# A change to a kernel

A Trainium2 kernel in raw Bass. Each change is traced through the code before it is run; then its result is given, and at the end why.

## The inputs

From the reference program:

~~~python
kernel_name = 'mk_xattn_ffn_d1_seqx_r4_91c804'
~~~

The reference program's inputs, by name, type and shape:

~~~text
x: float32 [4, 1024, 256]
ctx_1024: float32 [4, 77, 256]
mask_SxS2_ik0: int32 [1024, 77]
L0_xattn_Wq: float32 [256, 256]
L0_xattn_bq: float32 [256]
L0_xattn_Wk: float32 [256, 256]
L0_xattn_bk: float32 [256]
L0_xattn_Wv: float32 [256, 256]
L0_xattn_bv: float32 [256]
L0_xattn_Wo: float32 [256, 256]
L0_xattn_bo: float32 [256]
L0_ffn_gate_weight: float32 [32, 256]
L0_ffn_e_score_correction_bias: float32 [32]
L0_ffn_experts_gate_up: float32 [32, 256, 256]
L0_ffn_experts_down: float32 [32, 256, 128]
L0_ffn_shared_gate_w: float32 [256, 256]
L0_ffn_shared_up_w: float32 [256, 256]
L0_ffn_shared_down_w: float32 [256, 256]
~~~

## The kernel

This version passes the check below. Parts that the changes do not touch are left out, as marked.

~~~python
import concourse.bass as bass
from concourse import mybir
from contextlib import ExitStack
import itertools
import numpy as np
B, S, D = 4, 1024, 256
C, H, DH = 77, 16, 16
E, I, TOPK = 32, 128, 6
NG, GS, TOPG = 8, 4, 4
SI = 256
P = 128
KT = D // P
NT = B * S // P
SB = S // P
ROUTE_SCALE = 2.5
EPS = 1e-5
HC = H * C
NCH = -(-HC // P)
PV = DH + 1
HCOLS = 4 * C
MASKED = -float(2 ** 60)
REGION = B * S + P
SHARE = B * S // P
TAKEN, FIRST_TAKEN = -3.0e38, 3.0e38
ROWS = P + E * REGION
NTB = -(-((B * S * TOPK + E * (P - 1)) // P) // 16) * 16
RX = 12
# ... lines 28 to 34 stand in the diff
WORK = 13056
TS = 8
NPL = (NT - TS) // 2
CLEARS = TOPK * NT - (NT - 4)
NX = NT - TS
def chunk_head(c):
    return min(P * c // C, H - 3)
CONST = {}
def _const_layout():
    at = 0
    for name, n in (("ident", P), ("submask", 2), ("vmask", NCH * 3), ("half_neg", E), ("ones", P),
                    ("iota", E), ("regcol", 2), ("third", 3), ("tri", P), ("rep", HCOLS),
                    ("shares", E), ("step", 2 * NT + 2)):
        CONST[name] = (at, at + n)
        at += n
    return at
NCONST = _const_layout()
NFIRST = CONST["iota"][0]
def constants():
    c = np.zeros((P, NCONST + NTB), np.float32)
# ... lines 55 to 68 left out
    c[:, NCONST:] = np.arange(NTB)[None] + 1
# ... lines 70 to 72 left out
    put("ones", 1.0)
    put("rep", p == np.arange(HCOLS)[None] % C)
    put("shares", np.where(p < (REGION - P * SHARE) // SHARE, 2 * SHARE, SHARE) * np.arange(E)[None]
        + np.where(p < P // (2 * SHARE), 2 * SHARE, 0))
# ... lines 77 to 82 left out
def build(nc, x, mask, wq, wk, wv, wo, bqk, bvo, ctx_t, gate_w, gate_b, egu, edn, sgu, sdn, const_in, ids_in, out):
    fp32, bf16, i32, u32 = mybir.dt.float32, mybir.dt.bfloat16, mybir.dt.int32, mybir.dt.uint32
    ALU, ACT, AX = mybir.AluOpType, mybir.ActivationFunctionType, mybir.AxisListType
    rows = nc.dram_tensor("rows", (ROWS, D), fp32, kind="Internal").ap()
    yrows = nc.dram_tensor("yrows", (NTB * P, D), fp32, kind="Internal").ap()
    tabd = nc.dram_tensor("tabd", (5, E, NT), fp32, kind="Internal").ap()
    with ExitStack() as ctx:
        def sb(name, shape, dt=fp32):
            return ctx.enter_context(nc.sbuf_tensor(name, shape, dt))
        S_ = {}
        def sem(name):
            S_[name] = ctx.enter_context(nc.semaphore(name))
            return S_[name]
# ... lines 96 to 112 left out
        work = sb("work", [P, WORK])
# ... lines 114 to 124 left out
        gtop = sb("gtop", [P, 8])
        gleft = sb("gleft", [P, NG + 8 - TOPG])
        masked = sb("masked", [P, E + 8 - TOPK])
        etop = sb("etop", [P, 8])
        eleft = sb("eleft", [P, E + 8 - TOPK])
        sel = sb("sel", [P, NT, E], bf16)
        selcum = sb("selcum", [P, E], bf16)
        wsel = sb("wsel", [P, NT, E])
        wnorm = sb("wnorm", [P, 3, NT])
        place = sb("place", [P, E, NT])
        stepb = sb("stepb", [P, 2 * NT + 2], bf16)
        regionb = sb("regionb", [P, E], bf16)
# ... lines 137 to 143 stand in the diff
            v = base[:, at:at + n]
            names = "abcd"[:len(shape) - 1]
            if len(shape) > 2:
                v = v.rearrange("p (%s) -> p %s" % (" ".join(names), " ".join(names)),
                                **{k: d for k, d in zip(names[1:], shape[2:])})
            return v, at + n
        wk_sb, at = carve(wdn, 0, [P, KT, D])
        wv_sb, at = carve(wdn, at, [P, KT, D])
        ctxT, at = carve(wdn, at, [P, KT, B * C])
        vrows, at = carve(wdn, at, [P, B, D])
        bv_row, at = carve(wdn, at, [P, D])
        gb_row, at = carve(wdn, at, [P, E])
        bo_f, at = carve(wdn, at, [P, D])
        bo_r, at = carve(wdn, at, [P, D])
        bo_s, at = carve(wdn, at, [P, D])
        assert at <= E * D
        maskw = wgu[:, 0:S].bitcast(i32)
        bo_p = wgu[:, S:S + 3 * P]
        x1w = wdn[:, (E - NX) * D:]
        at = 0
        for shape in ([P, 2, D],) * 6 + ([P, 2, NCH * P], [P, NCH, P], [P, 4, D], [P, KT, D], [P, KT, D], [P, KT, E],
                      [P, 2, B, 2 * C], [P, B, NCH, 3, PV], [P, S // 2], [P, HCOLS // 2]):
            v_, at = carve(work, at, shape)
# ... lines 167 to 169 left out
        jrow = spare1.rearrange("p a d -> p (a d)")[:, 0:NTB]
        hold = spare1.rearrange("p a d -> p (a d)")[:, NTB:2 * D]
# ... lines 172 to 185 left out
        xe, at = carve(work, 0, [P, RX, D])
        xeT, at = carve(work, at, [P, 2, 2 * D])
        act, at = carve(work, at, [P, 2, 2 * I])
        hid, at = carve(work, at, [P, 2, 2 * I])
        eqk, at = carve(work, at, [P, TOPK, E])
        wst0, at = carve(work, at, [P, 2, 2 * KT * I])
        slotw, at = carve(work, at, [P, 2, 8])
        outb, at = carve(work, at, [P, 3, D])
        wst1a, at = carve(work, at, [P, 2 * KT * I])
        spare = work[:, at:at + 304]
        assert at <= 12 * 256 + 2 * NCH * P + NCH * P + 4 * D
        yg, yg_end = carve(work, 12 * 256 + 3 * NCH * P + 4 * D, [P, RG, D])
        bcA = yg[:, 0:4, :].rearrange("p a (e t) -> p (a e) t", t=NT)
        bcB = yg[:, 4:8, :].rearrange("p a (e t) -> p (a e) t", t=NT)
        ye, at = carve(work, yg_end, [P, YP, 2 * D])
        wst1b, at = carve(work, at, [P, 2 * KT * I])
        assert at <= WORK
        wst = [[wst0[:, 0, :], wst0[:, 1, :]], [wst1a, wst1b]]
        oh, at = carve(work, 12 * 256, [P, E * NT // P, NTB])
        begun, at = carve(work, at, [P, NT + 1])
        begun_i, at = carve(work, at, [P, NT + 1])
        fresh, at = carve(work, at, [P, NT])
        tab, at = carve(work, at, [P, 6 * NT])
        moved, at = carve(work, at, [P, 2 * NT + 2])
        slot, at = carve(work, at, [P, 2 * NT])
        odd, at = carve(work, at, [P, NT])
        odd_i, at = carve(work, at, [P, NT])
# ... lines 213 to 219 stand in the diff
        sc_ps = ctx.enter_context(nc.psum_tensor("sc_ps", [P, 4, 512], fp32))
        xT_ps = bank[1][:, 0:D].rearrange("p (k n) -> p k n", k=KT)
        q_ps = bank[1][:, 0:D]
        pT_ps = [bank[3], bank[2], bank[0]]
        pv_ps = bank[3][:, 0:H * PV]
        oT_ps = bank[0][:, 0:D]
        y_ps = bank[0][:, 0:D]
        x2T_ps = bank[2][:, 0:D].rearrange("p (k n) -> p k n", k=KT)
        lg_ps = bank[2][:, 0:E]
        rk_ps = bank[1][:, 0:E]
        gate_ps = sc_ps[:, 0, 0:SI]
        up_ps = sc_ps[:, 0, SI:2 * SI]
        dn_ps = sc_ps[:, 1, 0:D]
# ... lines 233 to 238 stand in the diff
        for name in ("ld_const ld_k ld_v ld_q ld_o ld_egu ld_edn ld_mask k_ps kbd_ready v_ps vrows vchunk_ps vbd_ready "
                     "top_ends bo_parts mask_ready repb_ready pad_ready probs_zero wg_free stats1_ready "
                     "gap mean1_ready norm1_ready tmp_ready var1_ready rstd1_ready "
                     "xn xT_ps xnT q_ps qT scores score_max0 score_max1 score_sub0 score_sub probs pT_ps0 pT_ps1 pT_ps2 pT0 pT1 pT2 pv o_rcp o "
                     "oT_ps oT y_ps x1 stats2 mv2 var2 rstd2 xn2 x2T_ps xn2T logits gate_exp "
                     "gate_add score sfc group expert sel rank place dest selcum "
                     "cum_ps fresh pos_ps sch tab tab_st tab_ld bc_ld named sch_ps table yaddr dest2 "
                     "ld_s up_ps th hidt dn_ps sbase ldn base wnorm "
                     "xeT_ps xeT gu_ps act hid laid0 laid1 ye_ps ye slotw part").split():
            sem(name)
        ld_x = [sem(f"ld_x{i}") for i in range(SB)]
        scat = [sem(f"scat{i}") for i in range(4)]
        pads_st = sem("pads_st")
        ld_xe = [sem(f"ld_xe{i}") for i in range(RX)]
        y_st = [sem(f"y_st{i}") for i in range(YP)]
        ld_y = [sem(f"ld_y{i}") for i in range(RG)]
        out_sts = [sem(f"out_st{i}") for i in range(3)]
        def need(eng, name, t, per=1):
            eng.wait_ge(S_[name], (t + 1) * per)
        def freed(eng, name, t, ring, per=1):
            if isinstance(t, int) and t < ring:
                return
            eng.wait_ge(S_[name], (t - (ring - 1)) * per)
        def stored(eng, m, s):
            if s:
                eng.wait_ge(scat[m], s * 16 * TOPK)
        def read_out(eng, name, t, ahead):
            n = t + ahead + 1
            if not isinstance(n, int):
                eng.wait_ge(S_[name], n)
            elif n > 0:
                eng.wait_ge(S_[name], min(n, NT))
        def const(name):
            lo, hi = CONST[name]
            return cst[:, lo:hi]
# ... lines 274 to 280 left out
                step(tile)
        def at_tile(tile, lag, stage):
            got = tile(lag)
            if got is not None:
                stage(*got)
        def over_pairs(step):
            for n in range(-1, NPR + 2):
                def tile(lag, n=n):
                    i = n - lag
                    return (i, i % UB, i // UB) if 0 <= i < NPR else None
                step(tile, n)
        def load_table(engine, row, j, n, top):
            _, got = nc.values_load_multi_w_load_instructions(
# ... lines 294 to 299 stand in the diff
        def _(sp):
            for k in range(KT):
                sp.dma_start(ctxT[:, k, :].rearrange("p (b c) -> p b c", b=B),
                             ctx_t[:, k * P:(k + 1) * P, :].rearrange("b p c -> p b c")).then_inc(S_["ld_k"], 16)
            sp.dma_start(cst[:, 0:NFIRST], const_in[:, 0:NFIRST]).then_inc(S_["ld_const"], 16)
            for s in range(SB):
                sp.dma_start(store[:, s * B * D:(s + 1) * B * D].rearrange("p (b d) -> p b d", b=B),
                             x[:, s * P:(s + 1) * P, :].rearrange("b p d -> p b d")).then_inc(ld_x[s], 16)
                if s == 0:
                    sp.dma_start(cst[:, NFIRST:NCONST], const_in[:, NFIRST:NCONST]).then_inc(S_["ld_mask"], 16)
                    sp.dma_start(maskw[0:C, :], mask).then_inc(S_["ld_mask"], 16)
            sp.dma_start(jrow, const_in[:, NCONST:NCONST + NTB]).then_inc(S_["ld_s"], 16)
            need(sp, "pad_ready", 0)
            sp.dma_start(wsgu[:, :, :], sgu.rearrange("(k p) n -> p k n", p=P)).then_inc(S_["ld_s"], 16)
            sp.dma_start(wsdn[:, :, :], sdn.rearrange("(k p) n -> p k n", p=P)).then_inc(S_["ld_s"], 16)
            def ld_down(e0):
                sp.dma_start(wdn[:, e0 * D:(e0 + 4) * D].rearrange("p (e n) -> p e n", e=4),
                             edn[e0:e0 + 4].rearrange("e p n -> p e n")).then_inc(S_["ld_edn"], 16)
            def ld_experts(t, m, s):
                need(sp, "x1", t)
                if t == 0:
                    need(sp, "wg_free", 0)
                if t < E // 2:
                    e0 = 2 * t
                    sp.dma_start(wgu[:, e0 * 512:(e0 + 2) * 512].rearrange("p (e k n) -> p e k n", e=2, k=KT),
                                 egu[e0:e0 + 2].rearrange("e (k p) n -> p e k n", p=P)).then_inc(S_["ld_egu"], 16)
                elif t == E // 2 + (E - NX) // 4:
                    need(sp, "sbase", TS - 1)
                    ld_down(E - B)
                elif t < E // 2 + (E - NX) // 4:
                    if t == E // 2:
                        sp.wait_ge(S_["kbd_ready"], 2)
                        need(sp, "vbd_ready", 0, B + NCH)
                        sp.wait_ge(S_["bo_parts"], 9)
                    ld_down(4 * t - 2 * E)
            ahead = rows[0:E * REGION, :].rearrange("(e r) d -> r e d", r=REGION)
            def st_pads(t, m, s):
                if t >= NT - E // 4:
                    e0 = 4 * (t - NT + E // 4)
                    sp.dma_start(ahead[0:P, e0:e0 + 4, :],
                                 padrow[:, :].unsqueeze(1).broadcast_to([P, 4, D])).then_inc(pads_st, 16)
            def step(tile):
                at_tile(tile, 0, ld_experts)
                at_tile(tile, 0, st_pads)
            over_tiles(step)
            def ld_behind(i):
                need(sp, "base", 2 * i + 1)
                ld_down(E - NX + 4 * i)
            ld_behind(0)
            need(sp, "tab", 0)
            sp.dma_start(tabd.rearrange("q e t -> e q t"),
                         tab[0:E, NT:6 * NT].rearrange("e (q t) -> e q t", q=5)).then_inc(S_["tab_st"], 16)
            need(sp, "tab_st", 0, 16)
            sp.dma_start(pc[:, :, :], tabd[0:2].rearrange("q e t -> q (e t)").rearrange("q (p c) -> p q c", p=P)
                         ).then_inc(S_["tab_ld"], 16)
            for i in range(1, (NPL - 4) // 2):
                ld_behind(i)
            sp.wait_ge(S_["table"], 2)
            sp.wait_ge(pads_st, 16 * E // 4)
            for one in scat:
                sp.wait_ge(one, 16 * TOPK * NT // 4)
            sp.wait_ge(S_["gap"], CLEARS)
            starts = {}
            def ld_tile(j):
                if j % UB == 0:
                    for i, r in enumerate(load_table(mybir.EngineType.SP, 2, j, UB, ROWS - P)):
                        starts[j + i] = r
                if j >= RX:
                    need(sp, "xeT_ps", (j - RX) // 2)
                sp.dma_start(xe[:, j % RX, :], rows[bass.ds(starts.pop(j), P), :]).then_inc(ld_xe[j % RX], 16)
            def st_rows(i):
                need(sp, "ye", i)
                if i >= YP:
                    sp.wait_ge(y_st[i % YP], 16 * (i // YP))
                sp.dma_start(yrows[2 * i * P:2 * (i + 1) * P, :].rearrange("(p w) d -> p (w d)", w=2),
                             ye[:, i % YP, :]).then_inc(y_st[i % YP], 16)
            def st_out(t):
                need(sp, "part", t, TOPK)
                b, s = t % B, t // B
                sp.dma_start(out[b, s * P:(s + 1) * P, :], outb[:, t % 3, :]).then_inc(out_sts[t % 3], 16)
            def ld_bc(q, to):
                sp.dma_start(to.rearrange("p e t -> p (e t)"), tabd[q:q + 1].rearrange("q e t -> q (e t)").broadcast_to([P, E * NT])
# ... lines 382 to 387 left out
            need(sp, "base", NPL - 1)
            ld_bc(2, bcA)
            ld_bc(4, bcB)
            for n in range(OUT0 + NT * TOPK // 2):
                if n == 3:
                    need(sp, "yaddr", 1)
                    ld_bc(3, bcB)
                if n < NPR:
                    st_rows(n)
                    for j in (2 * n + RX, 2 * n + RX + 1):
                        if j < NTB:
# ... lines 399 to 402 left out
            for i in range(3):
                sp.wait_ge(out_sts[i], 16 * len(range(i, NT, 3)))
        @block.gpsimd
        def _(pool):
            pool.memset(padrow[:, :], 0.0).then_inc(S_["pad_ready"], 1)
# ... lines 408 to 412 left out
            def inverse_part(i):
                mine = slice(PARTS[i], PARTS[i + 1])
                need(pool, "var1_ready", i)
                pool.tensor_tensor(rstd1[:, mine], tmp1[:, 0, mine], const("half_neg")[:, 0:PARTS[i + 1] - PARTS[i]],
# ... lines 417 to 439 left out
            def inverse_std(t0, t1):
                def stage(t, m, s):
                    if not t0 <= t < t1:
                        return
                    need(pool, "var2", t)
                    freed(pool, "xn2", t, 2)
                    pool.tensor_tensor(rstd2[:, m % 2:m % 2 + 1], var2[:, m % 2:m % 2 + 1], const("half_neg")[:, 0:1],
                                       ALU.pow).then_inc(S_["rstd2"], 1)
                return stage
            def step(tile):
                at_tile(tile, 3, scatter(0))
                at_tile(tile, 0, inverse_std(NT - 2, NT))
                at_tile(tile, 3, scatter(1))
# ... lines 453 to 469 stand in the diff
                        gap(spare)
                    pool.indirect_dma_start(yg[:, g % RG, :], None, yrows[0:2 * n * P, :],
# ... lines 472 to 477 stand in the diff
        def _(a):
            a.dma_start(wk_sb[:, :, :], wk.rearrange("(k p) n -> p k n", p=P)).then_inc(S_["ld_k"], 16)
            a.dma_start(bias_qk[:, :], bqk).then_inc(S_["ld_k"], 16)
            a.dma_start(wv_sb[:, :, :], wv.rearrange("(k p) n -> p k n", p=P)).then_inc(S_["ld_v"], 16)
            a.dma_start(bv_row[0:1, :], bvo[0:1, :]).then_inc(S_["ld_v"], 16)
            a.dma_start(wq_sb[:, :, :], wq.rearrange("(k p) n -> p k n", p=P)).then_inc(S_["ld_q"], 16)
            for i in range(3):
                a.dma_start(bo_f[i:i + 1, :], bvo[1:2, :]).then_inc(S_["ld_o"], 16)
            for dst, src in ((wo_sb, wo), (wg_sb, gate_w)):
                a.dma_start(dst[:, :, :], src.rearrange("(k p) n -> p k n", p=P)).then_inc(S_["ld_o"], 16)
            a.dma_start(gbias[:, :], gate_b.rearrange("(a n) -> a n", a=1).broadcast_to([P, E])).then_inc(S_["ld_o"], 16)
            def ev_v(pair):
                def stage(t, m, s):
                    if t == 0:
                        need(a, "v_ps", 2 * pair + 1)
                        a.activation(vrows[0:C, 2 * pair:2 * pair + 2, :].rearrange("p b d -> p (b d)"),
                                     bank[2 + pair][0:C, :], ACT.Copy).then_inc(S_["vrows"], 1)
# ... lines 495 to 512 left out
            def exps(t, m, s):
                need(a, "score_sub", t)
                a.activation(probs[:, m % 2, 0:HC], probs[:, m % 2, 0:HC], ACT.Exp,
                             scale=float(DH) ** -0.5).then_inc(S_["probs"], 1)
# ... lines 517 to 525 left out
                need(a, "oT_ps", t)
                freed(a, "y_ps", t, 2)
                a.activation(oT[:, m % 2, :], oT_ps, ACT.Copy).then_inc(S_["oT"], 1)
            def ev_x2T(t, m, s):
                need(a, "x2T_ps", t)
                a.activation(store[:, t * D:(t + 1) * D].rearrange("p (k n) -> p k n", k=KT), x2T_ps,
                             ACT.Copy).then_inc(S_["xn2T"], 1)
            def half_tanh(t, m, s):
                need(a, "up_ps", t)
                a.activation(store[:, t * D:(t + 1) * D], gate_ps, ACT.Tanh, scale=0.5).then_inc(S_["th"], 1)
            def gate_exp(t, m, s):
                need(a, "logits", t)
                freed(a, "gate_add", t, 2)
# ... lines 539 to 548 stand in the diff
                at_tile(tile, -1, ev_xT)
                at_tile(tile, -1, ev_v(0))
                at_tile(tile, -1, ev_v(1))
                at_tile(tile, 2, ev_oT)
                at_tile(tile, 1, ev_pT(0))
            over_tiles(step)
            for one in scat:
                a.wait_ge(one, 16 * TOPK * NT // 4)
            a.wait_ge(S_["ld_egu"], 16 * (E // 2))
            a.wait_ge(S_["table"], 2)
            def ev_xeT(i, m, q):
                need(a, "xeT_ps", i)
# ... lines 561 to 568 left out
            def lay_weights(i, m, q):
                if m == 0:
                    for w, e in enumerate(load_table(mybir.EngineType.Activation, 0, 2 * i, 2 * UB, E - 1)):
# ... lines 572 to 577 left out
            def ev_ye(i, m, q):
# ... lines 579 to 581 left out
                if i >= YP:
                    a.wait_ge(y_st[i % YP], 16 * (i // YP))
                a.activation(ye[:, i % YP, :], ps8[6 + m % 2], ACT.Copy).then_inc(S_["ye"], 1)
# ... lines 585 to 591 left out
        def _(pe):
            mm = nc.tensor.matmul
            ident = const("ident")
            pe.wait_ge(S_["ld_k"], 64)
            for h in range(2):
                for k in range(KT):
                    last = mm(ps8[4 + h][:, 0:B * C], wk_sb[:, k, h * P:(h + 1) * P], ctxT[:, k, :],
                              start=k == 0, stop=k == KT - 1)
            last.then_inc(S_["k_ps"], 1)
            ones_row = const("ones")[0:1, :]
            pe.wait_ge(S_["ld_const"], 16)
            def v_row(b):
                to = bank[2 + b // 2][0:C, b % 2 * D:(b % 2 + 1) * D]
                for k in range(KT):
                    mm(to, ctxT[:, k, b * C:(b + 1) * C], wv_sb[:, k, :], start=k == 0, stop=False)
                mm(to, ones_row[:, 0:C], bv_row[0:1, :], start=False, stop=True).then_inc(S_["v_ps"], 1)
# ... lines 608 to 613 left out
            def v_chunks(c0, c1):
                def stage(t, m, s):
# ... lines 616 to 619 left out
                    for c in range(c0, c1):
# ... lines 621 to 623 left out
                        mm(vchunk[c].rearrange("p (b n) -> p b n", b=B), const("rep")[0:C, off:off + P],
# ... lines 625 to 636 left out
            def q_proj(t, m, s):
# ... lines 638 to 641 left out
                for h in range(2):
                    for k in range(KT):
                        last = mm(q_ps[:, h * P:(h + 1) * P], wq_sb[:, k, h * P:(h + 1) * P],
                                  xnT[:, m % 2, k * P:(k + 1) * P], start=k == 0, stop=k == KT - 1)
                last.then_inc(S_["q_ps"], 1)
            def qk(t, m, s):
# ... lines 648 to 657 left out
                for r in range(4):
                    mm(sc_ps[:, r, 0:HCOLS], maskb[:, bass.ds(s * P, P)], repb[:, :], start=True, stop=False,
                       skip_group_check=True)
                for h in range(2):
                    for r in range(4):
                        last = mm(sc_ps[:, r, h * 2 * C:(h + 1) * 2 * C],
# ... lines 664 to 687 left out
            def pv(f):
                def stage(t, m, s):
# ... lines 690 to 692 left out
                    for c in range(4 * f, min(4 * f + 4, NCH)):
                        n0 = chunk_head(c) * PV
                        last = mm(pv_ps[:, n0:n0 + 3 * PV], pT[:, c, :], vbd[:, m, c, :, :].rearrange("p a b -> p (a b)"),
# ... lines 696 to 706 left out
            def o_proj(t, m, s):
# ... lines 708 to 712 left out
                for k in range(KT):
                    mm(y_ps, oT[:, m % 2, k * P:(k + 1) * P], wo_sb[:, k, :], start=k == 0, stop=False)
                mm(y_ps, onesb[0:3, :], bo3[:, :], start=False, stop=True).then_inc(S_["y_ps"], 1)
# ... lines 716 to 723 left out
            def gate(t, m, s):
                need(pe, "xn2T", t)
                read_out(pe, "xn2T", t, 0)
                for k in range(KT):
                    last = mm(lg_ps, store[:, t * D + k * P:t * D + (k + 1) * P], wg_sb[:, k, :], start=k == 0,
                              stop=k == KT - 1)
                last.then_inc(S_["logits"], 1)
            def rank(t, m, s):
# ... lines 732 to 736 left out
                mm(rk_ps, trib[:, :], sel[:, t, :], start=True, stop=False)
                mm(rk_ps, onesb[:, :], regionb[:, :], start=False, stop=False)
                mm(rk_ps, onesb[:, :], selcum[:, :], start=False, stop=True).then_inc(S_["rank"], 1)
            def up(t, m, s):
# ... lines 741 to 745 left out
                for g in range(2):
                    for h in range(2):
                        for k in range(KT):
                            last = mm((gate_ps, up_ps)[g][:, h * P:(h + 1) * P],
# ... lines 750 to 752 left out
            def dn(t, m, s):
# ... lines 754 to 757 left out
                for k in range(KT):
                    last = mm(dn_ps, store[:, t * D + k * P:t * D + (k + 1) * P], wsdn[:, k, :], start=k == 0,
                              stop=k == KT - 1)
                last.then_inc(S_["dn_ps"], 1)
            def late_down(p):
# ... lines 763 to 768 left out
                for t in (t0, t0 + 1):
                    for k in range(KT):
                        last = mm(late_ps(p)[:, (t - t0) * D:(t - t0 + 1) * D],
# ... lines 772 to 780 left out
            def count_chosen(t0, t1):
                for t in range(t0, t1):
                    last = mm(cum_ps, sel[:, t, :], stepb[:, NT - t:2 * NT + 1 - t], start=t == 0, stop=t == NT - 1)
# ... lines 784 to 805 left out
                at_tile(tile, 4, late_downs)
                at_tile(tile, 2, o_proj)
                at_tile(tile, 3, tr_x2)
                at_tile(tile, 0, v_chunks(6, NCH))
                at_tile(tile, 4, up)
                at_tile(tile, 5, dn)
                at_tile(tile, 4, count_early)
                at_tile(tile, 1, pv(0))
                at_tile(tile, 1, pv(1))
                at_tile(tile, 1, pv(2))
                at_tile(tile, 4, rank)
                at_tile(tile, 0, late_first)
                at_tile(tile, 0, later_tr_p)
# ... lines 819 to 824 stand in the diff
            def lay_table():
                for c in range(E * NT // P):
                    need(pe, "named", c)
                    last = mm(sch_ps, const("ones")[:, 0:1], oh[:, c, :], start=c == 0, stop=c == E * NT // P - 1)
                last.then_inc(S_["sch_ps"], 1)
            count_chosen(NT - 2, NT)
            late_down(4)
            number_blocks()
            for p in range(5, NPL):
                if p == NPL - 3:
                    lay_table()
                late_down(p)
            pe.wait_ge(S_["table"], 2)
# ... lines 838 to 847 left out
            def gate_up(i, m, q):
                if m == 0:
                    for w, e in enumerate(load_table(mybir.EngineType.PE, 0, 2 * i, 2 * UB, E - 1)):
# ... lines 851 to 853 left out
                for w in range(2):
                    need(pe, f"laid{w}", i)
                    for g in range(2):
                        for k in range(KT):
                            last = mm(ps8[2 + m % 2][:, (2 * w + g) * P:(2 * w + g + 1) * P],
# ... lines 859 to 861 left out
            def down(i, m, q):
# ... lines 863 to 866 left out
                for w in range(2):
                    e = expert.pop(2 * i + w)
                    last = mm(ps8[6 + m % 2][:, w * D:(w + 1) * D], hid[:, m % 2, w * P:(w + 1) * P],
# ... lines 870 to 877 left out
        def _(v):
            tt, ts, red = v.tensor_tensor, v.tensor_scalar, v.tensor_reduce
# ... lines 880 to 888 left out
            def x_variance(half):
                h = slice(PARTS[half], PARTS[half + 1])
                need(v, "stats1_ready", half)
                tt(mean1[:, h], me[:, h], mo[:, h], ALU.add).then_inc(S_["mean1_ready"], 1)
                tt(tmp1[:, 0, h], me[:, h], mo[:, h], ALU.subtract).then_inc(S_["tmp_ready"], 1)
                tt(tmp1[:, 1, h], ve[:, h], vo[:, h], ALU.add).then_inc(S_["tmp_ready"], 1)
                v.wait_ge(S_["tmp_ready"], 4 * half + 2)
                tt(tmp1[:, 0, h], tmp1[:, 0, h], tmp1[:, 0, h], ALU.mult).then_inc(S_["tmp_ready"], 1)
                ts(tmp1[:, 1, h], tmp1[:, 1, h], 1.0 / D, EPS, ALU.mult, ALU.add).then_inc(S_["tmp_ready"], 1)
                v.wait_ge(S_["mean1_ready"], 2 * half + 1)
                ts(mean1[:, h], mean1[:, h], 0.5, None, ALU.mult).then_inc(S_["mean1_ready"], 1)
                v.wait_ge(S_["tmp_ready"], 4 * half + 4)
                v.scalar_tensor_tensor(tmp1[:, 0, h], tmp1[:, 0, h], 0.25, tmp1[:, 1, h], ALU.mult,
                                       ALU.add).then_inc(S_["var1_ready"], 1)
# ... lines 903 to 909 left out
            vm = const("vmask").rearrange("p (c j) -> p c j", c=NCH)
# ... lines 911 to 914 left out
            third = const("third")
            steps = (lambda: v.tensor_copy(hi, f),
# ... lines 917 to 920 left out
                     lambda: ts(acc3, hi, third[0:3, 0:1], None, ALU.mult),
                     lambda: v.scalar_tensor_tensor(acc3, mid, third[0:3, 1:2], acc3, ALU.mult, ALU.add),
                     lambda: v.scalar_tensor_tensor(acc3, lo, third[0:3, 2:3], acc3, ALU.mult, ALU.add),
# ... lines 924 to 928 left out
            for h in range(2):
                for sub in range(2):
                    last = ts(kbd[:, h, :, sub * C:(sub + 1) * C],
                              ps8[4 + h][:, 0:B * C].rearrange("p (b c) -> p b c", b=B),
                              bias_qk[:, 2 + h:3 + h], const("submask")[:, sub:sub + 1], ALU.add, ALU.mult)
# ... lines 934 to 936 left out
            v.tensor_copy(repb[:, :], const("rep")[0:C, :]).then_inc(S_["repb_ready"], 1)
            v.tensor_copy(trib[:, :], const("tri")).then_inc(S_["repb_ready"], 1)
            v.tensor_copy(onesb[:, :], const("ones")).then_inc(S_["repb_ready"], 1)
            v.tensor_copy(regionb[:, :], const("shares")).then_inc(S_["repb_ready"], 1)
            v.tensor_copy(stepb[:, :], const("step")).then_inc(S_["repb_ready"], 1)
            ts(maskb[:, :], maskw[0:C, :], 0.0, MASKED, ALU.is_equal, ALU.mult).then_inc(S_["mask_ready"], 1)
# ... lines 943 to 945 left out
            def late_values(t, m, s):
                if t:
                    return
                for c in range(NCH):
                    if c % 2 == 0:
                        need(v, "vchunk_ps", c + 1)
                    tt(vbd[:, :, c, :, 0:DH], vchunk[c].rearrange("p (b j d) -> p b j d", b=B, j=3),
                       vm[:, c, :].unsqueeze(1).unsqueeze(3).broadcast_to([P, B, 3, DH]), ALU.mult).then_inc(S_["vbd_ready"], 1)
                x_shift(1)
            def late_bias(t, m, s):
# ... lines 956 to 959 left out
                for i, one in enumerate(steps):
                    one().then_inc(S_["bo_parts"], 1)
# ... lines 962 to 984 left out
            def shift(half):
                def stage(t, m, s):
# ... lines 987 to 989 left out
                    last = tt(probs[:, m % 2, 0:HC].rearrange("p (r h c) -> p r h c", r=4, h=4)[:, 2 * half:2 * half + 2],
                              four(half), mx4[:, 2 * half:2 * half + 2, :].unsqueeze(3).broadcast_to([P, 2, 4, C]),
# ... lines 992 to 998 left out
            def normalise(t, m, s):
                need(v, "o_rcp", t)
                freed(v, "oT_ps", t, 2)
                tt(o[:, m % 2, :].rearrange("p (h n) -> p h n", h=H), pvv[:, :, 0:DH],
                   rsum[:, :].unsqueeze(2).broadcast_to([P, H, DH]), ALU.mult).then_inc(S_["o"], 1)
            def residual(t, m, s):
# ... lines 1005 to 1007 left out
                tt(x1_at(t), y_ps, store[:, bass.ds(t * D, D)], ALU.add).then_inc(S_["x1"], 1)
# ... lines 1009 to 1014 left out
            def x1_var_eps(t, m, s):
                need(v, "mv2", t)
                freed(v, "rstd2", t, 2)
                ts(var2[:, m % 2:m % 2 + 1], mv2[:, m % 2, 1:2], EPS, None, ALU.add).then_inc(S_["var2"], 1)
            def norm2(t, m, s):
                need(v, "rstd2", t)
                stored(v, m, s)
                ts(rowb[:, m, 0:D], x1_at(t), mv2[:, m % 2, 0:1], rstd2[:, m % 2:m % 2 + 1],
                   ALU.subtract, ALU.mult).then_inc(S_["xn2"], 1)
            iota = const("iota")
            def gate_add(t, m, s):
                need(v, "gate_exp", t)
                ts(gsum[:, :], gexp[:, m % 2, :], 1.0, None, ALU.add).then_inc(S_["gate_add"], 1)
# ... lines 1028 to 1030 left out
            def corrected(t, m, s):
                need(v, "score", t)
                tt(sfc[:, :], score[:, m % 2, :], gbias[:, :], ALU.add).then_inc(S_["sfc"], 1)
# ... lines 1034 to 1042 left out
            def mask_groups(t, m, s):
                v.wait_ge(S_["group"], 3 * t + 3)
                v.scalar_tensor_tensor(masked[:, 0:E].rearrange("p (g n) -> p g n", g=NG),
                                       gleft[:, 0:NG].unsqueeze(2).broadcast_to([P, NG, GS]), TAKEN,
# ... lines 1047 to 1054 left out
            def expert_select(t, m, s):
                v.wait_ge(S_["expert"], 3 * t + 3)
                ts(sel[:, t, :], eleft[:, 0:E], TAKEN, None, ALU.is_equal).then_inc(S_["sel"], 1)
# ... lines 1058 to 1060 left out
            def gated(i):
                def stage(t, m, s):
                    mine = store[:, t * D:(t + 1) * D]
                    if i == 0:
                        need(v, "th", t)
                        v.scalar_tensor_tensor(mine, mine, 1.0, gate_ps, ALU.add, ALU.mult).then_inc(S_["hidt"], 1)
# ... lines 1067 to 1070 left out
            def add_shared(t, m, s):
                if t < TS:
                    need(v, "dn_ps", t)
                    tt(store[:, t * D:(t + 1) * D], dn_ps, x1_at(t), ALU.add).then_inc(S_["sbase"], 1)
# ... lines 1075 to 1077 left out
            def count_on(t, m, s):
                need(v, "rank", t)
                tt(selcum[:, :], selcum[:, :], sel[:, t, :], ALU.add).then_inc(S_["selcum"], 1)
# ... lines 1081 to 1083 left out
            def late_base(p):
# ... lines 1085 to 1087 left out
                tt(store[:, t * D:(t + 2) * D].rearrange("p (b d) -> p b d", b=2),
                   late_ps(p).rearrange("p (b d) -> p b d", b=2), x1, ALU.add).then_inc(S_["base"], 1)
# ... lines 1090 to 1126 left out
            v.memset(slot[0:E, 0:NT], 0.0).then_inc(S_["sch"], 1)
            v.memset(run[0:E, :, 0:NT], 0.0).then_inc(S_["sch"], 1)
            pos1, row, code, a_old, a_new = (tab[0:E, (1 + i) * NT:(2 + i) * NT] for i in range(5))
            back, lack, differ = moved[0:E, 0:NT + 1], moved[0:E, NT + 1:NT + 2], moved[0:E, NT + 2:2 * NT + 2]
            total = begun[0:E, NT:NT + 1]
            odd_int = odd_i[0:E, :].bitcast(i32)
            begun_int = begun_i[0:E, :].bitcast(i32)
            def begin_blocks():
                need(v, "cum_ps", 0)
                ts(begun_int, cum_ps, float(P - 1), None, ALU.add).then_inc(S_["sch"], 1)
                v.wait_ge(S_["sch"], 3)
                ts(begun_int, begun_int, 7, None, ALU.logical_shift_right).then_inc(S_["sch"], 1)
                v.wait_ge(S_["sch"], 4)
                v.tensor_copy(begun[0:E, :], begun_int).then_inc(S_["sch"], 1)
                v.wait_ge(S_["sch"], 5)
                v.scalar_tensor_tensor(lack, total, float(P), cum_ps[:, NT:NT + 1], ALU.mult,
                                       ALU.subtract).then_inc(S_["sch"], 1)
                tt(fresh[0:E, :], begun[0:E, 1:NT + 1], begun[0:E, 0:NT], ALU.subtract).then_inc(S_["fresh"], 1)
                ts(thr[0:E, :], begun[0:E, 0:NT], float(2 * P), const("regcol")[0:E, 0:1], ALU.mult,
                   ALU.add).then_inc(S_["sch"], 1)
                ts(code, begun[0:E, 0:NT], float(P * E), const("regcol")[0:E, 1:2], ALU.mult,
                   ALU.add).then_inc(S_["sch"], 1)
                v.wait_ge(S_["sch"], 8)
                ts(back, begun[0:E, :], total, lack, ALU.is_equal, ALU.mult).then_inc(S_["sch"], 1)
                v.wait_ge(S_["sch"], 9)
                v.scalar_tensor_tensor(row, back[:, 1:NT + 1], -float(E), code, ALU.mult, ALU.add).then_inc(S_["sch"], 1)
                v.scalar_tensor_tensor(thr[0:E, :], back[:, 0:NT], -2.0, thr[0:E, :], ALU.mult, ALU.add).then_inc(S_["sch"], 1)
                v.scalar_tensor_tensor(differ, back[:, 1:NT + 1], -float(P), back[:, 0:NT], ALU.add,
                                       ALU.subtract).then_inc(S_["sch"], 1)
            def follow_blocks():
                need(v, "pos_ps", 0)
                v.scalar_tensor_tensor(pos1, pos_ps, 1.0, fresh[0:E, :], ALU.add, ALU.mult).then_inc(S_["sch"], 1)
                v.wait_ge(S_["sch"], 13)
                ts(odd_int, pos1, 0.0, None, ALU.add).then_inc(S_["sch"], 1)
                v.wait_ge(S_["sch"], 14)
                ts(odd_int, odd_int, 1, None, ALU.bitwise_and).then_inc(S_["sch"], 1)
                v.wait_ge(S_["sch"], 15)
                v.tensor_copy(odd[0:E, :], odd_int).then_inc(S_["sch"], 1)
                v.wait_ge(S_["sch"], 16)
                v.scalar_tensor_tensor(slot[0:E, NT:2 * NT], odd[0:E, :], (P - 1) / P, pos1, ALU.mult,
                                       ALU.add).then_inc(S_["sch"], 1)
                v.wait_ge(S_["sch"], 17)
                v.scalar_tensor_tensor(differ, differ, 2 / P, slot[0:E, NT:2 * NT], ALU.mult, ALU.add).then_inc(S_["sch"], 1)
                before = slot[0:E, :]
                for i in range(5):
                    v.wait_ge(S_["sch"], i + 18)
                    after = run[0:E, i % 2, :]
                    tt(after[:, NT:2 * NT], before[:, NT:2 * NT], before[:, NT - 2 ** i:2 * NT - 2 ** i],
                       ALU.max).then_inc(S_["sch"], 1)
                    before = after
                last = before[:, NT - 1:2 * NT - 1]
                v.wait_ge(S_["sch"], 23)
                v.scalar_tensor_tensor(a_old, last, float(P), thr[0:E, :], ALU.mult, ALU.subtract).then_inc(S_["sch"], 1)
                tt(apart[0:E, :], differ, last, ALU.subtract).then_inc(S_["sch"], 1)
                v.wait_ge(S_["sch"], 25)
                ts(a_new, apart[0:E, :], float(P), None, ALU.mult).then_inc(S_["tab"], 1)
            def name_blocks():
                need(v, "tab_ld", 0, 16)
                v.wait_ge(S_["ld_s"], 48)
                for c in range(E * NT // P):
                    ts(oh[:, c, :], jrow, pc[:, 0, c:c + 1], pc[:, 1, c:c + 1], ALU.is_equal,
                       ALU.mult).then_inc(S_["named"], 1)
            def read_table():
                need(v, "sch_ps", 0)
                ts(codes[:, 0:NTB], sch_ps, float(E - 1), None, ALU.add).then_inc(S_["sch"], 1)
# ... lines 1192 to 1197 stand in the diff
                    v.scalar_tensor_tensor(bcA, place[:, :, :], float(E), bcA, ALU.mult, ALU.is_ge).then_inc(S_["yaddr"], 1)
                    return
                need(v, "yaddr", i - 1)
                if i == 1:
                    tt(bcA, bcA, bcB, ALU.mult).then_inc(S_["yaddr"], 1)
                if i == 2:
                    v.wait_ge(S_["bc_ld"], 48)
                    tt(bcA, bcA, bcB, ALU.add).then_inc(S_["yaddr"], 1)
                if i == 3:
                    v.scalar_tensor_tensor(bcA, place[:, :, :], 2.0, bcA, ALU.mult, ALU.add).then_inc(S_["yaddr"], 1)
                if i == 4:
                    v.scalar_tensor_tensor(place[:, :, :], place[:, :, :], 0.0, bcA, ALU.is_gt,
                                           ALU.mult).then_inc(S_["yaddr"], 1)
            def address_slots(t0, t1):
                if t0 == 0:
                    need(v, "yaddr", 0, 5)
                    for one in scat:
                        v.wait_ge(one, 16 * TOPK * NT // 4)
                for t in range(t0, t1):
                    v.max(dest[:, t, :], place[:, :, t]).then_inc(S_["dest2"], 1)
            begin_blocks()
            late_base(3)
            follow_blocks()
            for p in range(4, NPL - 4):
                late_base(p)
            red(wnorm[:, 0, :], wsel[:, :, :], AX.X, ALU.add).then_inc(S_["wnorm"], 1)
            v.wait_ge(S_["wnorm"], 1)
            ts(wnorm[:, 1, :], wnorm[:, 0, :], 1e-20, None, ALU.add).then_inc(S_["wnorm"], 1)
            v.wait_ge(S_["wnorm"], 2)
            v.reciprocal(wnorm[:, 2, :], wnorm[:, 1, :]).then_inc(S_["wnorm"], 1)
            v.wait_ge(S_["wnorm"], 3)
            ts(wnorm[:, 0, :], wnorm[:, 2, :], ROUTE_SCALE, None, ALU.mult).then_inc(S_["wnorm"], 1)
            v.wait_ge(S_["wnorm"], 4)
            name_blocks()
            late_base(NPL - 4)
# ... lines 1233 to 1238 stand in the diff
                need(v, "act", i)
                freed(v, "ye_ps", i, 2)
                tt(hid[:, m % 2, :].rearrange("p (w n) -> p w n", w=2), act[:, m % 2, :].rearrange("p (w n) -> p w n", w=2),
                   ps8[2 + m % 2].rearrange("p (w n) -> p w n", w=2)[:, :, I:2 * I], ALU.mult).then_inc(S_["hid"], 1)
            def slot_weights(t):
                freed(v, "slotw", t, 1, 3)
                tt(eqk[:, :, :], place[:, :, t].unsqueeze(1).broadcast_to([P, TOPK, E]),
                   dest[:, t, 0:TOPK].unsqueeze(2).broadcast_to([P, TOPK, E]), ALU.is_equal).then_inc(S_["slotw"], 1)
                v.wait_ge(S_["slotw"], 3 * t + 1)
                v.scalar_tensor_tensor(eqk[:, :, :], eqk[:, :, :], wnorm[:, 0, t:t + 1],
                                       wsel[:, t, :].unsqueeze(1).broadcast_to([P, TOPK, E]), ALU.mult,
                                       ALU.mult).then_inc(S_["slotw"], 1)
                v.wait_ge(S_["slotw"], 3 * t + 2)
                if t >= 2:
                    need(v, "part", t - 2, TOPK)
                red(slotw[:, t % 2, 0:TOPK], eqk[:, :, :], AX.X, ALU.add).then_inc(S_["slotw"], 1)
            def add_rows(t, k):
# ... lines 1256 to 1264 left out
                v.scalar_tensor_tensor(outb[:, t % 3, :], yg[:, g % RG, :], slotw[:, t % 2, k:k + 1], so_far, ALU.mult,
                                       ALU.add).then_inc(S_["part"], 1)
            def combine(n):
                for g in (2 * (n - ADD0), 2 * (n - ADD0) + 1):
# ... lines 1269 to 1274 left out
            def lay_weights(i, m, q):
                if m == 0:
                    for w, e in enumerate(load_table(mybir.EngineType.DVE, 0, 2 * i, 2 * UB, E - 1)):
# ... lines 1278 to 1280 left out
                v.tensor_copy(wst[0][m % 2], wgu[:, bass.ds(named.pop(2 * i) * 512, 512)]).then_inc(S_["laid0"], 1)
# ... lines 1282 to 1295 left out
            for n in range(NPR + 2, ADD0 + NT * TOPK // 2):
                combine(n)
def kernel(x, ctx_1024, mask_SxS2_ik0, L0_xattn_Wq, L0_xattn_bq, L0_xattn_Wk, L0_xattn_bk, L0_xattn_Wv, L0_xattn_bv,
# ... lines 1299 to 1306 left out
    const, ids = constants()
    arrays = {
# ... lines 1309 to 1316 left out
        "sdn": np.asarray(L0_ffn_shared_down_w).T, "const": const, "ids": ids,
# ... lines 1318 to 1324 left out
~~~

## The check

Each version is built for the chip and then run in the instruction-level simulator with its race detector on. The run must end, and the outputs must be finite and agree with the reference within bounds. A version can fail by a data race, a semaphore race, a deadlock, NaN or inf, wrong values, a read of memory that it has not written, or a refusal by the build. The simulator fills memory that was never written with NaN and refuses most reads of bytes that still belong to an earlier tile.

## Change 1, to the kernel above

~~~diff
--- before.py
+++ after.py
@@ -28,7 +28,7 @@
 YP = 4
 PARTS = (0, 4, 16, NT)
 RG = 10
-ADD0 = 24
+ADD0 = 21
 OUT0 = ADD0 + 3
 NPR = NTB // 2
 UA, UB = 4, 8
@@ -137,7 +137,7 @@
         dest = sb("dest", [P, NT, 8], u32)
         padrow = sb("padrow", [P, D])
         pc = sb("pc", [P, 2, E * NT // P])
-        table = sb("table", [1, 4 * P], i32)
+        table = sb("table", [1, 4 * P + YP * NT], i32)
         att = []
         def carve(base, at, shape):
             n = int(np.prod(shape[1:]))
@@ -213,7 +213,7 @@
         run, at = carve(work, at, [P, 2, 2 * NT])
         apart, at = carve(work, at, [P, NT])
         thr, at = carve(work, at, [P, NT])
-        codes, at = carve(work, at, [P, 2 * P])
+        codes, at = carve(work, at, [P, 2 * P + YP * NT])
         codes = codes[0:1, :].bitcast(i32)
         assert at <= 12 * 256 + 3 * NCH * P
         bank = [ctx.enter_context(nc.psum_tensor(f"bank{i}", [P, 512], fp32)) for i in range(4, 8)]
@@ -233,6 +233,7 @@
         cum_ps = bank[3][0:E, 0:NT + 1]
         pos_ps = bank[3][0:E, 64:64 + NT]
         sch_ps = bank[3][0:1, P:P + NTB]
+        begun_ps = bank[3][0:1, P + NTB:P + NTB + NT]
         VB = (4, 6, 7, 4, 6)
         ps8 = [sc_ps[:, i, :] for i in range(4)] + [b[:, :] for b in bank]
         vchunk = [ps8[VB[c // 2]][:, (c % 2) * B * 3 * DH:(c % 2 + 1) * B * 3 * DH] for c in range(NCH)]
@@ -294,6 +295,12 @@
                 table[0:1, row * P + j:row * P + j + n], engines=(engine,), min_val=0, max_val=top,
                 skip_runtime_bounds_check_because="the table's entries are clipped to this range where it is made")
             return got
+        def load_known(t, n):
+            at = 4 * P + t * YP
+            _, got = nc.values_load_multi_w_load_instructions(
+                table[0:1, at:at + n * YP], engines=(mybir.EngineType.Pool,), min_val=16, max_val=16 * NPR // YP,
+                skip_runtime_bounds_check_because="the counts are clipped to this range where they are made")
+            return [got[i * YP:(i + 1) * YP] for i in range(n)]
         def stored_before(t):
             return min(NPR, -(-(((t + 1) * P * TOPK + E * (P - 1)) // P) // 2))
         @block.sync
@@ -453,17 +460,16 @@
                 at_tile(tile, 0, inverse_std(0, NT - 2))
                 at_tile(tile, 0, late_inverse)
             over_tiles(step)
+            known = []
             def gather(t):
                 n = stored_before(t)
+                if t % 4 == 0:
+                    known.extend(load_known(t, 4))
                 need(pool, "dest2", t)
+                for one, stored_by in zip(y_st, known[t]):
+                    pool.wait_ge(one, stored_by)
                 for k in range(TOPK):
                     g = t * TOPK + k
-                    if g == 0:
-                        for i in range(n - YP, n):
-                            pool.wait_ge(y_st[i % YP], 16 * (i // YP + 1))
-                    elif k % 2 == 0 and n - 1 + k // 2 < NPR:
-                        i = n - 1 + k // 2
-                        pool.wait_ge(y_st[i % YP], 16 * (i // YP + 1))
                     if g >= RG:
                         need(pool, "part", g - RG)
                     if t < NT - 1:
@@ -472,6 +478,7 @@
                                             bass.IndirectOffsetOnAxis(ap=dest[:, t, k:k + 1], axis=0)
                                             ).then_inc(ld_y[g % RG], 16)
             need(pool, "base", NPL - 1)
+            pool.wait_ge(S_["table"], 3)
             for t in range(NT):
                 gather(t)
         @block.scalar
@@ -539,10 +546,10 @@
                 a.activation(gexp[:, m % 2, :], lg_ps, ACT.Exp, scale=-1.0).then_inc(S_["gate_exp"], 1)
             def step(tile):
                 at_tile(tile, 2, ev_pT(1))
-                at_tile(tile, 5, half_tanh)
                 at_tile(tile, 1, exps)
                 at_tile(tile, 0, ev_q)
                 at_tile(tile, 4, ev_x2T)
+                at_tile(tile, 5, half_tanh)
                 at_tile(tile, -1, norm1)
                 at_tile(tile, 1, ev_pT(2))
                 at_tile(tile, 4, gate_exp)
@@ -819,6 +826,7 @@
             over_tiles(step)
             def number_blocks():
                 need(pe, "fresh", 0)
+                mm(begun_ps, const("ones")[0:E, 0:1], begun[0:E, 1:NT + 1], start=True, stop=True)
                 mm(pos_ps, const("tri")[0:E, 0:E], fresh[0:E, :], start=True, stop=False)
                 mm(pos_ps, const("ones")[0:E, 0:E], begun[0:E, 0:NT], start=False,
                    stop=True).then_inc(S_["pos_ps"], 1)
@@ -1192,6 +1200,14 @@
                 v.wait_ge(S_["sch"], 26)
                 ts(table[:, 0:NTB], codes[:, 0:NTB], E - 1, None, ALU.bitwise_and).then_inc(S_["table"], 1)
                 ts(table[:, 2 * P:2 * P + NTB], codes[:, 0:NTB], 5, None, ALU.logical_shift_right).then_inc(S_["table"], 1)
+            def count_stored():
+                by_tile = codes[:, 2 * P:2 * P + YP * NT].rearrange("p (t r) -> p t r", r=YP)
+                for r in range(YP):
+                    ts(by_tile[:, :, r], begun_ps, float(2 * YP - 1), float(2 * YP - 1 - 2 * r), ALU.max,
+                       ALU.add).then_inc(S_["sch"], 1)
+                v.wait_ge(S_["sch"], 26 + YP)
+                ts(table[:, 4 * P:4 * P + YP * NT], codes[:, 2 * P:2 * P + YP * NT], 3, 4, ALU.logical_shift_right,
+                   ALU.logical_shift_left).then_inc(S_["table"], 1)
             def address_rows(i):
                 if i == 0:
                     v.wait_ge(S_["bc_ld"], 32)
@@ -1233,6 +1249,7 @@
             read_table()
             for p in range(NPL - 3, NPL):
                 late_base(p)
+            count_stored()
             v.wait_ge(S_["table"], 2)
             v.wait_ge(S_["ld_egu"], 16 * (E // 2))
             def hidden(i, m, q):
~~~

### Trace

1. Hunks in order.
 - `ADD0` 24→21, so `OUT0` is 24.
 - `table` grows to [1, 640] i32.
 - `codes` grows from 256 to 384 words in `work`.
 - `begun_ps` is new: bank[3], partition 0, columns 352:384.
 - `load_known` is new: Pool register loads from `table[512:]`.
 - `gather` loses its static `y_st` waits and gains waits on loaded counts. Pool also waits `table` >= 3.
 - `half_tanh` moves after `exps`, `ev_q` and `ev_x2T` on ACT.
 - PE gains one matmul in `number_blocks`.
 - DVE gains `count_stored`, which touches `sch`, `codes` and `table`.

2. Sizes. NT=32 and E=32. NTB: 28640//128 = 223, rounded up to 16s gives 224. NPR=112. `codes` starts at 3072+1792+33+33+32+192+66+64+32+32+128+32+32 = 5540 and ends at 5924. The assert limit is 6912, so it fits.

3. Who shares words 5796:5924 of `work`? The earlier tenant is the `[P, NCH, P]` block at 5632:6912. `count_stored` follows `need(v, "sch_ps", 0)`, which comes after PE's attention work. The later tenant is `wst0` at 5312:6336. It is written by DVE's own `v.tensor_copy(wst[0][m % 2], ...)`, after `count_stored` in the same stream. DVE then waits only for `table` 2, so the third table write may not be waited for. Its read of `codes` precedes the copy on a strict FIFO engine, and an earlier read ahead of a later write is harmless there. ACT's printed weight destination `wst1a` is at 7120:7632, apart from `codes`.

4. The matmul `mm(begun_ps, const("ones")[0:E, 0:1], begun[0:E, 1:NT + 1], ...)` has K=32, M=1, N=32, with fp32 operands as its neighbours have. `begun` is written before `fresh`, and DVE waits `sch` 5 before the `fresh` op. So `need(pe, "fresh", 0)` covers it. Columns 352:384 follow `sch_ps` at 128:352, and 384 <= 512.

5. Do later `start=True` matmuls in bank[3] lose `begun_ps`? The Trainium skill's PSUM page states that the first matmul of a group clears bits, not data. The `begun_ps` group is one finished matmul, so nothing is left to accumulate. `pos_ps` opens after it and keeps its own two-step sum. DVE's `need(v, "pos_ps", 0)` also orders `begun_ps`, because the Trainium skill's TensorE page has matmuls completing in program order.

6. Bank[3] during `count_stored`. PE may already be past `table` 2. `ye_ps` uses ps8[7], the same bank, for odd pairs, but `down` needs `hid`, which DVE makes after `count_stored`. `gate_up` uses ps8[2] and ps8[3]. The banks of `late_ps` and the expert transposes are left out. `late_down(NPL-3)` onwards already runs beside the `sch_ps` read, so a bank[3] assignment there is not indicated, though it is not shown.

7. Semaphore arithmetic. `sch`: memsets 2; `begin_blocks` reaches 12; `follow_blocks` reaches 25; `read_table` makes 26. Four column writes give 30 = 26+YP, as waited. `table` has two increments, then the third. Waits for 2 stay tied to the first two on one engine.

8. Count formula. Blocks begun through tile t: b. Pairs needed: ceil(b/2). On ring slot r: floor((b+7-2r)/8). The code gives `(max(b,7)+7-2r) >> 3 << 4`.
 - b=32: r=0 gives 39>>3 = 4, r=3 gives 33>>3 = 4. That is 16 pairs, correct.
 - b=33: r=0 gives 5, r=1 gives 38>>3 = 4. That is 17 pairs.
 - The floor b=7, r=3 gives 8>>3 = 1, value 16 = min_val.
 - b=223, r=0: 230>>3 = 28, value 448 = 16*112/4 = max_val.

 The writes are small integers, exact in fp32, into an i32 view. The second op is two logical shifts from i32 SBUF to i32 SBUF. Layout `(t r)` matches `at = 4*P + t*YP`. Loads at t=0, 4, ..., 28 each take 16 values, the last ending at 640. `pool.wait_ge(S_["table"], 3)` precedes every load.

9. Is one `y_st` value unambiguous? `st_rows` waits `y_st[i % YP]` >= 16*(i//YP) before reissuing, so one DMA is in flight per semaphore. A full multiple of 16 means that store has landed.

10. The removed waits covered every pair below n = 3t+19. The new ones cover only pairs begun. The source view is still `yrows[0:2 * n * P, :]`, so pairs 16..18 may be in flight at t=0 while the view names them. Are those rows read? The tokens of tile t sit only in blocks numbered below b, since numbering follows `begun` by tile. Would a range-based detector object? `st_pads` writes into `rows` from t=24 with no `scat` wait while indirect scatters to `rows` may still be open, and the passing code gets through that. The scatter's destination view is left out, so this is evidence and not proof that touched rows are what is compared. The Trainium skill does not say how the detector treats an indirect source.

11. `ADD0` 21 and deadlock. The first combine of tile t is at n=21+3t. At worst it needs pair 3t+18, which is n-3. By then DVE should have issued `hid` for that pair, with at most lag 2 implied by `over_pairs` running to NPR+1. Stores need PE, ACT and SP steps two or more pairs back. SP reaches `st_out(t)` at n=26+3t, after parts finish at DVE step 23+3t. The loop ends agree: DVE's last n=116 gives g=190 and 191. `need(pool, "part", g - RG)` looks back 10 gathers. The calls of `address_slots` are left out; tile t's must precede its first combine at n=21+3t.

12. `half_tanh` move. In ACT step n it now follows `exps(n-1)`, `ev_q(n)` and `ev_x2T(n-4)`. `up(n-5)` overwrites sc_ps bank 0, so the part of scores n-1 in that bank must already be read; `exps` likely adds no cycle. `tr_x2(n-4)` precedes `up(n-5)` on PE, so `ev_x2T` is ready. `ev_q(n)` needs `q_proj(n)` in bank[1], shared with `rk_ps`. A cycle would arise if `q_proj(n)` waited for DVE's read of `rank(n-5)` and DVE took that after waiting for `th(n-5)`. That DVE order and the `q_proj` waits are left out, so no cycle is established. The data hazard closes: `half_tanh` still has `need(a, "up_ps", t)`, and its store slot belongs to tile t alone.

13. Registers. `known` keeps all 128 values, unlike the `pop` of other loads. At most 16 are needed at once by use. No printed line limits this.

14. Weighing: no printed line shows a certain fault. The riskiest access is the gather over a view wider than the awaited stores; the loop `pool.wait_ge(one, stored_by)` covers all rows actually addressed. Smaller risks are the `half_tanh` order (hang) and the retained registers (build). The forecast is that the version should pass.

Verdict before the run: it passes the check (chance of passing: 66 in 100).

### Result

The version failed with a data race.

~~~text
RaceCondition: Single-core race (core 0)
WRITE(work) without proper synchronization with prior op READ(work) which is DVE instruction #1020, but this WRITE is only synchronized with DVE instructions through #1019.
Prior Instruction I-17633 : DVE TensorScalarPtr wait:S[sch]>=30 out=[dt.int32@table_set+512:[[640, 1], [1, 128]]] in=[dt.int32@work_set+5796:[[13056, 1], [1, 128]], 3, 4] op0=AluOpType.logical_shift_right reverse0=False op1=AluOpType.logical_shift_left reverse1=False apply_transpose=False is_tensor_scalar_addr=False is_scalar_tensor_tensor=False is_tensor_tensor_scan=False negate_second_output=False  update:S[table]++1
Current Instruction I-17669 : DVE TensorCopy out=[dt.float32@work_set+5312:[[13056, 128], [1, 512]]] in=[dt.float32@wgu_set:R[DVE_tmp_17674][[16384, 128], [1, 512]]]  update:S[laid0]++1
~~~

## Trying a fix

Step 3 names the pair and wrongly clears it by queue order. I-17633, DVE #1020, reads `codes` at 5796:5924; I-17669 fills 5312:5824, `wst[0][0]`. They share 28 words, and DVE's wait stops at `table` 2, before #1020's increment. DVE must wait for 3.

~~~diff
--- before.py
+++ after.py
@@ -1251,5 +1251,5 @@
                 late_base(p)
             count_stored()
-            v.wait_ge(S_["table"], 2)
+            v.wait_ge(S_["table"], 3)
             v.wait_ge(S_["ld_egu"], 16 * (E // 2))
             def hidden(i, m, q):
~~~

The third `table` increment completes #1020, so both `wst0` halves are written only after the last read of `codes`. The increment already stands ahead of the wait, so no new cycle arises and no space total changes. A hidden second fault remains possible: the gather's view is wider than its awaited stores, and the `half_tanh` order and `ADD0` of 21 are not proven free of a hang. These keep the odds moderate. Chance of passing: 70 in 100.

The patched version ran through, but was refused by a rule of the check.

~~~text
loaded_wait: it waits on a semaphore against a value that is loaded from memory and that nothing bounds; a chip waits for ever on a negative one: load it with value_load(min_val=, max_val=), which asserts them, or wait against max(value, 0): ['Pool_tmp_load_table_3443', 'Pool_tmp_load_table_3444', 'Pool_tmp_load_table_3445', 'Pool_tmp_load_table_3446', 'Pool_tmp_load_table_3447', 'Pool_tmp_load_table_3448', 'Pool_tmp_load_table_3449', 'Po
~~~

### A second try, on top of the first

The first cause was right and its race is gone: the patched version ran through. A fault that the race had hidden now shows. The new message, which is cut inside its list of names, refuses Pool waits on loaded values that nothing bounds. They come from `load_known`: it passes `min_val=16` and the maximum 16 * 112 // 4 = 448, but `skip_runtime_bounds_check_because` turns the assertion off, so both are only promised. `gather` then uses the values in `pool.wait_ge(one, stored_by)`. `load_table` skips the check too, but its printed uses are addresses, not wait counts. `count_stored` does clip low: r=3 with b<=7 gives 8>>3 = 1, so 16; b=223 with r=0 gives 28, so 448. A repair must enforce these bounds at the load, before every wait; asking for the assertion there leaves all waits and counts unchanged.

~~~diff
--- before.py
+++ after.py
@@ -299,6 +299,5 @@
             at = 4 * P + t * YP
             _, got = nc.values_load_multi_w_load_instructions(
-                table[0:1, at:at + n * YP], engines=(mybir.EngineType.Pool,), min_val=16, max_val=16 * NPR // YP,
-                skip_runtime_bounds_check_because="the counts are clipped to this range where they are made")
+                table[0:1, at:at + n * YP], engines=(mybir.EngineType.Pool,), min_val=16, max_val=16 * NPR // YP)
             return [got[i * YP:(i + 1) * YP] for i in range(n)]
         def stored_before(t):
~~~

Without the skip argument the load should assert 16 to 448 on each of its values, which is what the rule asks for. Every count lies in that range, so no assertion should fire. The version already ran to the end, so the race and deadlock risks are mostly spent. What remains is whether this loader asserts by default in a form the rule accepts, and whether the added Pool instructions need more registers. A pass is likely. Chance of passing: 77 in 100.

The patched version passed the check.

The run confirms that the default assertion satisfies the rule and that 16 to 448 holds on this input; it was not run on a chip. That the loader asserts by default was a guess at unprinted code, now borne out. Together the patches meet both rules and keep the loaded waits. `count_stored` already clips every count to at least 16, so no negative count stood behind the second message: the last patch changes no wait value and only adds the assertion. "DVE must wait for 3" is too strong, since room for `codes` outside `wst0` would also serve. "A repair must enforce these bounds at the load" is too strong as well: the message also accepts a wait against `max(value, 0)`. `ADD0` and the `half_tanh` move passed only with the rest, so neither is proven alone.

## Why change 1 failed

The checker wants a VectorE write after a VectorE read covered by a wait, where no drain stands between them, even on that one engine; the first message shows this rule. Before the change, `codes` ended at 5796 and its last two readers were exactly the increments that `table` >= 2 covers.

The second rule also comes from its message: a loaded value used as a wait count needs a bound that is enforced, by an assertion at the load or by `max(value, 0)` at the wait, since a chip waits for ever on a negative one. The old `gather` waited only for constants, so its waits never met that rule.

For the race, a chip is likely unharmed, since the read is short and comes first, but this is not run. The Trainium skill's PSUM page calls the VectorE queue strict FIFO, while its VectorE page lets an op that is not held start earlier and reports stale reads after writes, which is the other order. Harm is not settled.

The trace in hindsight. Step 3 found the exact pair and wrote that "an earlier read ahead of a later write is harmless there", without asking what the race detector accepts. Its own remark that "the third table write may not be waited for" was the fault.

The printed code showed the rule: `slot_weights` opens with `freed(v, "slotw", t, 1, 3)`, so DVE waits for its own earlier `red` that reads `eqk` before overwriting `eqk`.

Step 7 has the counts 30 and 3 right, but did not ask which reader the third increment covers. Step 8 checked the values against `min_val` and `max_val`, yet never asked whether anything enforces them; `skip_runtime_bounds_check_because` stood in the same diff as the new waits. Step 14 then saw no certain fault and ranked the gather first, though the patched version passes with the gather unchanged.

To carry over. When a reused buffer gains a later reader, check that a wait orders its next tenant's write after that read, even when reader and writer share VectorE, or place the buffer apart from that tenant; queue order did not satisfy this checker. When a wait count is loaded from memory, check that its bounds are enforced, by an assertion or by a clamp at the wait, and not only promised.
